# Cross-attention pipeline: moving the value projection, its evacuation and the context reload earlier in each step

A Trainium2 kernel in raw Bass, reviewed for correctness before it was run.

## The reference

~~~python
import numpy as np
import jax
import jax.numpy as jnp
def _softmax(x, axis=-1):
    return jax.nn.softmax(x, axis=axis)
def _gelu(x):
    return jax.nn.gelu(x, approximate=True)
def _silu(x):
    return jax.nn.silu(x)
def _sigmoid(x):
    return jax.nn.sigmoid(x)
def _layernorm(x, axis=-1, eps=1e-05):
    m = jnp.mean(x, axis=axis, keepdims=True)
    v = jnp.var(x, axis=axis, keepdims=True)
    return (x - m) / jnp.sqrt(v + eps)
def _scatter_add(tgt, idx, src, axis=0):
    return tgt.at[idx].add(src)
def _segment_sum(src, seg, n):
    return jax.ops.segment_sum(src, seg, n)
kernel_name = 'mk_decoder_postln_d1_seqx_r4_c05083'
def setup_inputs(seed: int=0):
    np.random.seed(seed)
    _w = jnp.asarray
    def _rec_inputs():
        import jax
        import jax.numpy as jnp
        _rk = jax.random.key(seed)
        x = -0.0002928 + 1 * jax.random.normal(jax.random.fold_in(_rk, 1), (16, 100, 256), jnp.float32)
        _lenS = 100 - jax.random.randint(jax.random.fold_in(_rk, 7), (16,), 0, max(1, 100 // 4) + 1, jnp.int32)
        _lenS2 = 361 - jax.random.randint(jax.random.fold_in(_rk, 8), (16,), 0, max(1, 361 // 4) + 1, jnp.int32)
        _ctx_1024P = jax.random.normal(jax.random.fold_in(_rk, 11), (16, 16, 256), jnp.float32)
        _ctx_1024c = jax.random.dirichlet(jax.random.fold_in(_rk, 511), 0.3 * jnp.ones((16,), jnp.float32), (16, 361))
        _ctx_1024t = jnp.einsum('bsk,bkd->bsd', _ctx_1024c, _ctx_1024P)
        _ctx_1024t = _ctx_1024t * jax.lax.rsqrt(jnp.mean(jnp.square(_ctx_1024t)) + 1e-12) * 0.953939
        ctx_1024 = -1.39393e-06 + 0.999914 * (_ctx_1024t + 0.3 * jax.random.normal(jax.random.fold_in(_rk, 611), (16, 361, 256), jnp.float32))
        return (x, ctx_1024)
    x, ctx_1024 = _rec_inputs()
    def _L0_attn_setup():
        import jax, jax.numpy as jnp
        import numpy as np
        B, L, D = (8, 512, 256)
        LEARNED = 64
        WINDOWS = (32.0, 64.0, 128.0, 256.0)
        def _forward(x, Wq, Wk, Wv, Wqkv, bqkv, Wop, W2, b2):
            dt = x.dtype
            Bs, Ls, Ds = x.shape
            windows = jnp.asarray(WINDOWS, dt)
            G = windows.shape[0]
            dh = Ds // G
            BIG = jnp.asarray(1e+18, dt)
            q_in = x @ Wq.T
            _k_unused = x @ Wk.T
            _v_unused = x @ Wv.T
            qkv = (q_in @ Wqkv.T + bqkv).reshape(Bs, Ls, 3, Ds)
            q = qkv[:, :, 0].reshape(Bs, Ls, G, dh)
            k = qkv[:, :, 1].reshape(Bs, Ls, G, dh)
            v = qkv[:, :, 2].reshape(Bs, Ls, G, dh)
            scale = jnp.asarray(1.0 / np.sqrt(Ls), dt)
            scores = jnp.einsum('blgd,bmgd->bglm', q, k) * scale
            h = jax.nn.relu(q_in) @ Wop.T
            dx = jax.nn.sigmoid(h @ W2.T + b2) * Ls
            dx_g = dx[:, None, :, :] + windows[None, :, None, None]
            idx = jnp.arange(Ls)
            dist = jnp.abs(idx[:, None] - idx[None, :]).astype(dt)
            win_mask = jnp.where(idx[None, :] < idx[:, None], BIG, dist)
            masked = jnp.where(win_mask[None, None] > dx_g, -BIG, scores)
            s2 = masked + scores
            attn = jax.nn.softmax(s2, axis=-1)
            out = jnp.einsum('bglm,bmgd->blgd', attn, v).reshape(Bs, Ls, Ds)
            return out
        key = jax.random.key(seed)
        ks = jax.random.split(key, 9)
        s = 0.02
        return {'x': jax.random.normal(ks[0], (B, L, D), jnp.float32), 'Wq': jax.random.normal(ks[1], (D, D), jnp.float32) * s, 'Wk': jax.random.normal(ks[2], (D, D), jnp.float32) * s, 'Wv': jax.random.normal(ks[3], (D, D), jnp.float32) * s, 'Wqkv': jax.random.normal(ks[4], (3 * D, D), jnp.float32) * s, 'bqkv': jnp.zeros((3 * D,), jnp.float32), 'Wop': jax.random.normal(ks[5], (LEARNED, D), jnp.float32) * s, 'W2': jax.random.normal(ks[6], (1, LEARNED), jnp.float32) * s, 'b2': jnp.zeros((1,), jnp.float32)}
    _L0_attn_all = _L0_attn_setup()
    _L0_attn_in = {k: v for k, v in _L0_attn_all.items() if k in ('Wq', 'Wk', 'Wv', 'Wqkv', 'bqkv', 'Wop', 'W2', 'b2')}
    del _L0_attn_all
    def _L0_xattn_setup():
        import jax, jax.numpy as jnp
        import numpy as np
        DIM = 256
        NUM_HEAD = 16
        DIM_HEAD = DIM // NUM_HEAD
        key = jax.random.key(seed)
        ks = jax.random.split(key, 11)
        B, S = (2, 512)
        s = 1.0 / np.sqrt(DIM)
        return {'query': jax.random.normal(ks[0], (B, S, DIM), jnp.float32), 'key': jax.random.normal(ks[1], (B, S, DIM), jnp.float32), 'value': jax.random.normal(ks[2], (B, S, DIM), jnp.float32), 'wq': jax.random.normal(ks[3], (DIM, DIM), jnp.float32) * s, 'bq': jax.random.normal(ks[4], (DIM,), jnp.float32) * s, 'wk': jax.random.normal(ks[5], (DIM, DIM), jnp.float32) * s, 'bk': jax.random.normal(ks[6], (DIM,), jnp.float32) * s, 'wv': jax.random.normal(ks[7], (DIM, DIM), jnp.float32) * s, 'bv': jax.random.normal(ks[8], (DIM,), jnp.float32) * s, 'wo': jax.random.normal(ks[9], (DIM, DIM), jnp.float32) * s, 'bo': jax.random.normal(ks[10], (DIM,), jnp.float32) * s}
    _L0_xattn_all = _L0_xattn_setup()
    _L0_xattn_in = {k: v for k, v in _L0_xattn_all.items() if k in ('wq', 'bq', 'wk', 'bk', 'wv', 'bv', 'wo', 'bo')}
    del _L0_xattn_all
    def _L0_ffn_setup():
        import jax, jax.numpy as jnp
        import numpy as np
        D, F, E, K = (256, 688, 8, 2)
        key = jax.random.key(seed)
        k0, k1, k2, k3, k4 = jax.random.split(key, 5)
        s = 0.02
        x = jax.random.normal(k0, (2, 128, D), jnp.float32)
        Ws = jax.random.normal(k1, (D, E), jnp.float32) * s
        bs = jnp.zeros((E,), jnp.float32)
        Wg = jax.random.normal(k2, (E, D, F), jnp.float32) * s
        Wu = jax.random.normal(k3, (E, D, F), jnp.float32) * s
        Wd = jax.random.normal(k4, (E, F, D), jnp.float32) * s
        return {'x': x, 'Ws': Ws, 'bs': bs, 'Wg': Wg, 'Wu': Wu, 'Wd': Wd}
    _L0_ffn_all = _L0_ffn_setup()
    _L0_ffn_in = {k: v for k, v in _L0_ffn_all.items() if k in ('Ws', 'bs', 'Wg', 'Wu', 'Wd')}
    del _L0_ffn_all
    return {'x': x, 'ctx_1024': ctx_1024, 'L0_attn_Wq': _L0_attn_in['Wq'], 'L0_attn_Wk': _L0_attn_in['Wk'], 'L0_attn_Wv': _L0_attn_in['Wv'], 'L0_attn_Wqkv': _L0_attn_in['Wqkv'], 'L0_attn_bqkv': _L0_attn_in['bqkv'], 'L0_attn_Wop': _L0_attn_in['Wop'], 'L0_attn_W2': _L0_attn_in['W2'], 'L0_attn_b2': _L0_attn_in['b2'], 'L0_xattn_wq': _L0_xattn_in['wq'], 'L0_xattn_bq': _L0_xattn_in['bq'], 'L0_xattn_wk': _L0_xattn_in['wk'], 'L0_xattn_bk': _L0_xattn_in['bk'], 'L0_xattn_wv': _L0_xattn_in['wv'], 'L0_xattn_bv': _L0_xattn_in['bv'], 'L0_xattn_wo': _L0_xattn_in['wo'], 'L0_xattn_bo': _L0_xattn_in['bo'], 'L0_ffn_Ws': _L0_ffn_in['Ws'], 'L0_ffn_bs': _L0_ffn_in['bs'], 'L0_ffn_Wg': _L0_ffn_in['Wg'], 'L0_ffn_Wu': _L0_ffn_in['Wu'], 'L0_ffn_Wd': _L0_ffn_in['Wd']}
def reference(x, ctx_1024, L0_attn_Wq, L0_attn_Wk, L0_attn_Wv, L0_attn_Wqkv, L0_attn_bqkv, L0_attn_Wop, L0_attn_W2, L0_attn_b2, L0_xattn_wq, L0_xattn_bq, L0_xattn_wk, L0_xattn_bk, L0_xattn_wv, L0_xattn_bv, L0_xattn_wo, L0_xattn_bo, L0_ffn_Ws, L0_ffn_bs, L0_ffn_Wg, L0_ffn_Wu, L0_ffn_Wd):
    import jax
    import jax.numpy as jnp
    def _L0_attn_ref(x, Wq, Wk, Wv, Wqkv, bqkv, Wop, W2, b2):
        import jax, jax.numpy as jnp
        import numpy as np
        B, L, D = (8, 512, 256)
        LEARNED = 64
        WINDOWS = (32.0, 64.0, 128.0, 256.0)
        def _forward(x, Wq, Wk, Wv, Wqkv, bqkv, Wop, W2, b2):
            dt = x.dtype
            Bs, Ls, Ds = x.shape
            windows = jnp.asarray(WINDOWS, dt)
            G = windows.shape[0]
            dh = Ds // G
            BIG = jnp.asarray(1e+18, dt)
            q_in = x @ Wq.T
            _k_unused = x @ Wk.T
            _v_unused = x @ Wv.T
            qkv = (q_in @ Wqkv.T + bqkv).reshape(Bs, Ls, 3, Ds)
            q = qkv[:, :, 0].reshape(Bs, Ls, G, dh)
            k = qkv[:, :, 1].reshape(Bs, Ls, G, dh)
            v = qkv[:, :, 2].reshape(Bs, Ls, G, dh)
            scale = jnp.asarray(1.0 / np.sqrt(Ls), dt)
            scores = jnp.einsum('blgd,bmgd->bglm', q, k) * scale
            h = jax.nn.relu(q_in) @ Wop.T
            dx = jax.nn.sigmoid(h @ W2.T + b2) * Ls
            dx_g = dx[:, None, :, :] + windows[None, :, None, None]
            idx = jnp.arange(Ls)
            dist = jnp.abs(idx[:, None] - idx[None, :]).astype(dt)
            win_mask = jnp.where(idx[None, :] < idx[:, None], BIG, dist)
            masked = jnp.where(win_mask[None, None] > dx_g, -BIG, scores)
            s2 = masked + scores
            attn = jax.nn.softmax(s2, axis=-1)
            out = jnp.einsum('bglm,bmgd->blgd', attn, v).reshape(Bs, Ls, Ds)
            return out
        return _forward(x, Wq, Wk, Wv, Wqkv, bqkv, Wop, W2, b2)
    def _L0_xattn_ref(query, key, value, wq, bq, wk, bk, wv, bv, wo, bo):
        import jax, jax.numpy as jnp
        import numpy as np
        DIM = 256
        NUM_HEAD = 16
        DIM_HEAD = DIM // NUM_HEAD
        B, S, _ = query.shape
        def proj(x, w, b):
            y = x @ w.T + b
            return y.reshape(B, -1, NUM_HEAD, DIM_HEAD).transpose(0, 2, 1, 3)
        Q = proj(query, wq, bq).astype(jnp.float32)
        K = proj(key, wk, bk).astype(jnp.float32)
        V = proj(value, wv, bv).astype(jnp.float32)
        energy = jnp.einsum('bhqd,bhkd->bhqk', Q, K) / np.sqrt(DIM_HEAD).astype(np.float32)
        attn = jax.nn.softmax(energy, axis=-1)
        out = jnp.einsum('bhqk,bhkd->bhqd', attn, V)
        out = out.transpose(0, 2, 1, 3).reshape(B, S, DIM)
        return out @ wo.T + bo
    def _L0_ffn_ref(x, Ws, bs, Wg, Wu, Wd):
        import jax, jax.numpy as jnp
        import numpy as np
        D, F, E, K = (256, 688, 8, 2)
        b, n, d = x.shape
        xt = x.reshape(-1, d)
        logits = xt @ Ws + bs
        topk_w, topk_idx = jax.lax.top_k(logits, K)
        topk_w = jax.nn.softmax(topk_w, axis=-1)
        combine = jnp.sum(jax.nn.one_hot(topk_idx, E, dtype=xt.dtype) * topk_w[..., None], axis=1)
        g = jnp.einsum('td,edf->tef', xt, Wg)
        u = jnp.einsum('td,edf->tef', xt, Wu)
        h = jax.nn.silu(g) * u
        y = jnp.einsum('tef,efd->ted', h, Wd)
        out = jnp.einsum('ted,te->td', y, combine)
        return out.reshape(b, n, d)
    x = _layernorm(x + _L0_attn_ref(x, L0_attn_Wq, L0_attn_Wk, L0_attn_Wv, L0_attn_Wqkv, L0_attn_bqkv, L0_attn_Wop, L0_attn_W2, L0_attn_b2), axis=-1)
    x = _layernorm(x + _L0_xattn_ref(x, ctx_1024, ctx_1024, L0_xattn_wq, L0_xattn_bq, L0_xattn_wk, L0_xattn_bk, L0_xattn_wv, L0_xattn_bv, L0_xattn_wo, L0_xattn_bo), axis=-1)
    x = _layernorm(x + _L0_ffn_ref(x, L0_ffn_Ws, L0_ffn_bs, L0_ffn_Wg, L0_ffn_Wu, L0_ffn_Wd), axis=-1)
    return x
_drawn_inputs = setup_inputs
def setup_inputs(seed=0):
    import zlib
    import numpy as np
    out = dict(_drawn_inputs(seed))
    spreads = {'L0_attn_bqkv': (0.0, 0.1), 'L0_ffn_bs': (0.0, 0.799)}
    factors = {'L0_attn_Wop': 8.0,
     'L0_attn_W2': 8.0,
     'L0_xattn_bq': 4.609,
     'L0_xattn_bk': 8.0,
     'L0_ffn_Ws': 3.382,
     'L0_ffn_Wg': 2.913,
     'L0_ffn_Wu': 2.882,
     'L0_ffn_Wd': 2.877}
    for name, (base, spread) in spreads.items():
        noise = np.random.default_rng([zlib.crc32(name.encode()), seed]).standard_normal(out[name].shape)
        drawn = base * np.exp(spread * noise) if base else spread * noise
        out[name] = jnp.asarray(drawn.astype(out[name].dtype))
    for name, factor in factors.items():
        out[name] = (out[name] * factor).astype(out[name].dtype)
    return out
~~~

## The kernel before

This version passed the check below.

Parts that the change does not touch are left out, as marked.

~~~python
from contextlib import ExitStack
import numpy as np
import concourse.bass as bass
from concourse import mybir
F32 = mybir.dt.float32
BF16 = mybir.dt.bfloat16
U32 = mybir.dt.uint32
I32 = mybir.dt.int32
ALU = mybir.AluOpType
ACT = mybir.ActivationFunctionType
AX_X = mybir.AxisListType.X
P = 128
NB, L, D = 16, 100, 256
T = NB * L
KC = D // P
EPS = 1e-5
G, DG = 4, 64
WINDOWS = (32.0, 64.0, 128.0, 256.0)
NW = sum(w < L - 1 for w in WINDOWS)
PAIRS = NB // 2
BIG = 1e18
CTX = 361
H, DH = 16, 16
NCH = 3
CH = (CTX - 1) // NCH
CM = CH + 1
KQ = CTX + L
SLOTS = 6
PARTS = 3
SR = SLOTS * DH
VW = DH + 1
VC = 32
HG = P // VC
NG = H // HG
HH = H // 2
MR = PARTS * HH
MS = slice(SR, SR + MR)
E, F = 8, 688
TILES = (2 * T) // P + E - 1
FH = F // 2
FC = (F + P - 1) // P
FR = F - (FC - 1) * P
# ... lines 43 to 58 left out
def wait(eng, sem, count):
    if not isinstance(count, int) or count > 0:
        eng.wait_ge(sem, count)
def stand(eng, waits_met):
    eng.sem_inc(waits_met, 1)
def self_attention(nc, ps, ident, x, xT, wqT, wqkvT, bqk, bqkv, wop, w2T, b2, wg, wu, WG, WU, cross,
                   x1d, x1Td):
    with ExitStack() as ctx:
        def sb(name, shape, dt=F32):
            return ctx.enter_context(nc.sbuf_tensor(name, shape, dt))
        def sem(name):
            return ctx.enter_context(nc.semaphore(name))
# ... lines 71 to 115 left out
        qk_mm, qk_ev = sem("qk_mm"), sem("qk_ev")
        v_mm, v_ev = sem("v_mm"), sem("v_ev")
        dx_mm, dx_ev, thr_step, mask_ok = sem("dx_mm"), sem("dx_ev"), sem("thr_step"), sem("mask_ok")
        s_mm, s2_step, s2_ok, p_ok = sem("s_mm"), sem("s2_step"), sem("s2_ok"), sem("p_ok")
# ... lines 120 to 125 left out
        B_QIN, B_QK, B_V, B_S, B_PV = 0, 1, 3, 4, 6
        N_W = 5 * 16
        with nc.Block() as block:
# ... lines 129 to 178 left out
            def _(pool):
# ... lines 180 to 207 left out
                def rstd_of(g):
                    pool.wait_ge(mv_ok, 2 * g + 2)
                    stand(pool, pool_stands)
                    pool.tensor_scalar(ve[:, :], mv[:, :, 1], EPS, None, ALU.add).then_inc(ve_ok, 1)
                    pool.wait_ge(ve_ok, g + 1)
# ... lines 213 to 219 left out
            def _(pe):
# ... lines 221 to 229 left out
                def qk(g, half):
# ... lines 231 to 238 left out
                    mm.then_inc(qk_mm, 1)
                def values(g):
                    wait(pe, xT_ev, g - 2)
                    for u in range(2):
                        for k in range(KC):
                            mm = pe.matmul(ps[0:L, B_V, u * D:(u + 1) * D], qinT[:, k, u * L:(u + 1) * L],
                                           wqkv_sb[:, k, 2 * D:3 * D], start=(k == 0), stop=(k == KC - 1))
                    mm.then_inc(v_mm, 1)
                def learned_window(g):
                    pe.wait_ge(r_ok, g + 1)
# ... lines 249 to 294 left out
                qk(0, 1)
                values(0)
                pe.wait_ge(w_in, N_W)
                for k in range(KC):
# ... lines 299 to 304 left out
                def step(g, first=False):
                    q_in(g)
                    qk(g, 0)
                    qk(g, 1)
                    values(g)
                    turn_probs(g - 1)
                    learned_window(g)
# ... lines 312 to 326 left out
            def _(act):
# ... lines 328 to 345 left out
                def v_out(g):
                    act.wait_ge(v_mm, g + 1)
                    wait(act, pv_mm, 2 * g)
                    act.activation(va[:, :, :, 0:DG], ps[0:L, B_V, :].rearrange("p (u h d) -> p u h d", u=2, h=G),
# ... lines 350 to 403 left out
            def _(dve):
# ... lines 405 to 412 left out
                def normalise(g):
                    for u in range(2):
# ... lines 415 to 426 left out
                        if u == 0:
                            wait(dve, rstd_ok, g)
                        stand(dve, dve_stands)
                        dve.bn_aggr(mv[:, u, :], stats[:, u, :]).then_inc(mv_ok, 1)
                def apply(g):
# ... lines 432 to 484 left out
class CrossOperands:
    def __init__(self, nc, ctx, ctxT, wqT, wkT, wvT, woT, bqk, bv, bo, ws):
        def sb(name, shape):
            return ctx.enter_context(nc.sbuf_tensor(name, shape, F32))
# ... lines 489 to 497 left out
        self.st = [ctx.enter_context(nc.sbuf_tensor(f"st{u}", [SR + MR, H, KQ], BF16)) for u in range(2)]
# ... lines 499 to 518 left out
def cross_attention(nc, ps, ident, ctxT, cross, x1d, x1Td, x2d, accd, LG):
    with ExitStack() as ctx:
        def sb(name, shape, dt=F32):
            return ctx.enter_context(nc.sbuf_tensor(name, shape, dt))
        def sem(name):
            return ctx.enter_context(nc.semaphore(name))
# ... lines 525 to 530 left out
        mhalf = sb("mhalf2", [L, 1])
        x1T_sb = sb("x1T_sb", [P, KC, L])
        x1_sb = sb("x1_sb", [L, D])
        x1b = sb("x1b", [L, D])
        kf = sb("kf", [P, KC, KQ])
        rf = sb("rf", [P, KC, KQ])
        parts = [sb(f"parts{u}", [P, KC, SLOTS, KQ], BF16) for u in range(2)]
        pr = sb("cpr", [CM, 2 * HG, NCH * L])
        oT = sb("oT", [P, NG, L])
        mx = sb("cmx", [L, 2, HH])
        mxr = sb("mxr", [L, 2, HH])
        mxp = sb("mxp", [L, 2, SR + MR], BF16)
        rc = sb("crc", [L, H, 1])
        at = sb("at", [L, D])
        atT = sb("atT", [P, KC, L])
        xr = sb("cxr", [L, D])
        stats = sb("cstats", [L, 6])
        mv = sb("cmv", [L, 2])
        ve = sb("cve", [L, 1])
        rstd = sb("crstd", [L, 1])
        x2 = sb("x2", [L, D])
        x2T = sb("x2T", [P, KC, L])
        names = ("ones_set c_step c_mm c_ok kf_set x1T_in x1_in k_mm q_mm k_ev q_ev k1_ok r_ok k2_ok k3_ok "
                 "v_mm v_ev s_mm max_ok t_mm exp_ok pv_mm oT_ev o_mm rc_ok at_ok aT_mm aT_ev wo_mm x1b_ok wo_rd st_ok mv_ok "
                 "ve_ok rstd_ok x2_ok x2_out x2T_mm x2T_ev lg_mm lg_ev").split()
        (ones_set, c_step, c_mm, c_ok, kf_set, x1T_in, x1_in, k_mm, q_mm, k_ev, q_ev, k1_ok, r_ok, k2_ok,
         k3_ok, v_mm, v_ev, s_mm, max_ok, t_mm, exp_ok, pv_mm, oT_ev, o_mm, rc_ok, at_ok, aT_mm, aT_ev, wo_mm, x1b_ok,
         wo_rd, st_ok, mv_ok, ve_ok, rstd_ok, x2_ok, x2_out, x2T_mm, x2T_ev, lg_mm, lg_ev) = [sem("c_" + n) for n in names]
        dve_stands, pool_stands, sp_stands = sem("c_dve_stands"), sem("c_pool_stands"), sem("c_sp_stands")
        cx_in = [sem(f"cx_in{u}") for u in range(2)]
        kq_in = [sem(f"kq_in{u}") for u in range(2)]
        mxp_step = [sem(f"mxp_step{u}") for u in range(2)]
        mxp_ok = [sem(f"mxp_ok{u}") for u in range(2)]
        mT_mm = [sem(f"mT_mm{u}") for u in range(2)]
        mT_ev = [sem(f"mT_ev{u}") for u in range(2)]
        B_S, B_T, B_O, M0, M1, M2 = 0, 2, 4, 5, 6, 7
        def steps(emit, eng):
            def one(b, lo):
                emit(b, 0 <= lo + 2 < NB, 0 <= lo + 1 < NB, 0 <= lo < NB, 0 <= lo - 1 < NB, lo + 3 < NB)
            for b in (-2, -1, 0, 1):
                one(Step(0, b), b)
            with eng.Fori(0, (NB - 6) // 2) as i:
                for c in (2, 3):
                    one(Step(i, c), c)
            for b in range(NB - 4, NB + 1):
                one(Step(0, b), b)
        with nc.Block() as block:
            @block.sync
            def _(sp):
                def load_ctx(b):
                    sp.dma_start(cx[b.par][:, :, :], ctxT[bass.ds(b.n, 1), :, :, :].rearrange("o p k c -> p (o k) c"))\
                        .then_inc(cx_in[b.par], 16)
                def load_x1T(b):
                    sp.dma_start(x1T_sb[:, :, :], x1Td[bass.ds(b.n, 1), :, :, :].rearrange("o p k l -> p (o k) l"))\
                        .then_inc(x1T_in, 16)
                def load_x1(b):
                    sp.dma_start(x1_sb[:, :], x1d[bass.ds(b.n, 1), :, :].rearrange("o l d -> (o l) d")).then_inc(x1_in, 16)
                load_x1T(Step(0, 0))
                def stack(b, half):
                    hs = slice(half * HH, (half + 1) * HH)
                    src = parts[b.par]
                    wait(sp, kq_in[half], 16 * SLOTS * b.n)
                    for s in range(SLOTS):
                        sp.dma_start(st[b.par][s:SR:SLOTS, hs, :], src[:, half, s, :]).then_inc(kq_in[half], 16)
                def emit(b, kq, s, t, tail, more):
                    if kq and more:
                        sp.wait_ge(q_mm, b.n + 3)
                        load_x1T(b + 3)
                    if kq:
                        sp.wait_ge(k3_ok, 2 * b.n + 5)
                        stand(sp, sp_stands)
                        wait(sp, t_mm, H * b.n + HH)
                        stand(sp, sp_stands)
                        stack(b + 2, 0)
                    if s and more:
                        sp.wait_ge(v_mm, 2 * b.n + 4)
                        stand(sp, sp_stands)
                        load_ctx(b + 3)
                    if t:
                        wait(sp, x1b_ok, b.n)
                        load_x1(b)
                    if tail:
                        sp.wait_ge(x2_ok, b.n)
                        for dst in (x2d, accd):
                            sp.dma_start(dst[bass.ds((b.n - 1) * L, L), :], x2[:, :]).then_inc(x2_out, 16)
                    if kq:
                        sp.wait_ge(k3_ok, 2 * b.n + 6)
                        stand(sp, sp_stands)
                        wait(sp, t_mm, H * b.n + H)
                        stand(sp, sp_stands)
                        stack(b + 2, 1)
                steps(emit, sp)
                sp.wait_ge(x2_out, 32 * NB)
            @block.gpsimd
            def _(pool):
                pool.memset(mhalf[:, :], -0.5).then_inc(ones_set, 1)
                pool.memset(mxp[:, :, 0:SR], 0.0).then_inc(ones_set, 1)
                pool.tensor_scalar_mul(negid[:, :], ident[0:L, 0:L], -1.0).then_inc(ones_set, 1)
                def part(half, r):
                    return mxp[:, half, SR + r * HH:SR + (r + 1) * HH]
                def split_maximum(b, half):
                    pool.wait_ge(max_ok, H * b.n + HH * (half + 1))
                    wait(pool, mT_mm[half], b.n)
                    stand(pool, pool_stands)
                    pool.tensor_copy(part(half, 0), mx[:, half, :]).then_inc(mxp_step[half], 1)
                    pool.wait_ge(mxp_step[half], 3 * b.n + 1)
                    pool.tensor_tensor(mxr[:, half, :], mx[:, half, :], part(half, 0),
                                       ALU.subtract).then_inc(mxp_step[half], 1)
                    pool.wait_ge(mxp_step[half], 3 * b.n + 2)
                    stand(pool, pool_stands)
                    pool.tensor_copy(part(half, 1), mxr[:, half, :]).then_inc(mxp_step[half], 1)
                    pool.wait_ge(mxp_step[half], 3 * b.n + 3)
                    pool.tensor_tensor(part(half, 2), mxr[:, half, :], part(half, 1),
                                       ALU.subtract).then_inc(mxp_ok[half], 1)
                def emit(b, kq, s, t, tail, more):
                    if t:
                        split_maximum(b, 1)
                    if tail:
                        pool.wait_ge(x1_in, 16 * b.n)
                        wait(pool, wo_rd, b.n - 1)
                        pool.wait_ge(c_ok, 1)
                        pool.tensor_tensor(x1b[:, :], x1_sb[:, :], cbc[:, :], ALU.add).then_inc(x1b_ok, 1)
                    if s:
                        split_maximum(b + 1, 0)
                    if tail:
                        pool.wait_ge(mv_ok, b.n)
                        stand(pool, pool_stands)
                        pool.tensor_scalar(ve[:, :], mv[:, 1:2], EPS, None, ALU.add).then_inc(ve_ok, 1)
                        pool.wait_ge(ve_ok, b.n)
                        pool.tensor_tensor(rstd[:, :], ve[:, :], mhalf[:, :], ALU.pow).then_inc(rstd_ok, 1)
                steps(emit, pool)
            @block.tensor
            def _(pe):
                pe.wait_ge(ones_set, 3)
                pe.wait_ge(c_step, 2)
                for k in range(KC):
                    mm = pe.matmul(ps[0:L, B_O, 0:D], bvr[:, k, :], wo_sb[:, k, :], start=(k == 0), stop=(k == KC - 1))
                mm.then_inc(c_mm, 1)
                pe.wait_ge(c_ok, 1)
                def query_scores(b, h):
                    half, hh = divmod(h, HH)
                    if hh == 0:
                        pe.wait_ge(kq_in[half], 16 * SLOTS * (b.n + 1))
                    wait(pe, max_ok, H * b.n + h - 1)
                    pe.matmul(ps[0:L, B_S + h % 2, 0:CTX], st[b.par][0:SR, h, CTX:KQ], st[b.par][0:SR, h, 0:CTX],
                              start=True, stop=True).then_inc(s_mm, 1)
# ... lines 677 to 699 left out
                    pe.wait_ge(mxp_ok[half], b.n + 1)
                    bank = M1
                    if half == 0:
                        pe.wait_ge(v_ev, 2 * b.n + 1)
                    else:
                        bank = M2
                        wait(pe, lg_ev, b.n - 1)
                    pe.matmul(ps[0:SR + MR, bank, 0:L], mxp[:, half, :],
                              negid[:, :], start=True, stop=True).then_inc(mT_mm[half], 1)
                def keys(b, m):
                    if m == 0:
                        wait(pe, cx_in[b.par], 16 * b.half)
                        wait(pe, x2T_ev, b.n - 3)
                    else:
                        wait(pe, mT_ev[0], b.n - 1)
                    for k in range(KC):
                        mm = pe.matmul(ps[:, M0 + m, 0:CTX], wk_sb[:, k, m * P:(m + 1) * P], cx[b.par][:, k, :],
                                       start=(k == 0), stop=(k == KC - 1))
                    mm.then_inc(k_mm, 1)
                def queries(b):
                    pe.wait_ge(x1T_in, 16 * (b.n + 1))
                    wait(pe, mT_ev[1], b.n - 1)
                    for m in range(KC):
                        for k in range(KC):
                            mm = pe.matmul(ps[:, M2, m * L:(m + 1) * L], wq_sb[:, k, m * P:(m + 1) * P],
                                           x1T_sb[:, k, :], start=(k == 0), stop=(k == KC - 1))
                    mm.then_inc(q_mm, 1)
                def values(b, c):
                    bank, o = (M1, c * D) if c < 2 else (M2, 0)
                    for k in range(KC):
                        mm = pe.matmul(ps[0:CM, bank, o:o + D], cx[b.par][:, k, c * CH:c * CH + CM], wv_sb[:, k, :],
                                       start=(k == 0), stop=(k == KC - 1))
                    if c > 0:
                        mm.then_inc(v_mm, 1)
                def emit(b, kq, s, t, tail, more):
                    if kq and not t:
                        wait(pe, q_ev, b.n + 2)
                        keys(b + 2, 0)
                        keys(b + 2, 1)
                        queries(b + 2)
                    for h in range(H):
                        if s:
                            query_scores(b + 1, h)
                        if t:
                            key_scores(b, h)
                        if h == 0:
                            if tail:
                                weigh_values(b - 1, NG - 1)
                            if kq and t:
                                keys(b + 2, 0)
                        if h == 0 and t:
                            turn_maximum(b, 1)
                        if h == 1 and kq and t:
                            keys(b + 2, 1)
                        if h == 2 and kq and t:
                            queries(b + 2)
                        if h == 2 and tail:
                            pe.wait_ge(oT_ev, b.n)
                            if kq:
                                pe.wait_ge(k_ev, 2 * b.n + 5)
                            for g in range(NG):
                                mm = pe.transpose(ps[0:L, M0, g * P:(g + 1) * P], oT[:, g, :], ident[:, :])
                            mm.then_inc(o_mm, 1)
                        if h == 5 and tail:
                            pe.wait_ge(at_ok, b.n)
                            for k in range(KC):
                                mm = pe.transpose(ps[:, M0, k * L:(k + 1) * L], at[:, k * P:(k + 1) * P], ident[0:L, 0:L])
                            mm.then_inc(aT_mm, 1)
                        if h == 5 and s:
                            pe.wait_ge(k_ev, 2 * b.n + 6 if kq else 2 * NB)
                            if b.c >= 0:
                                wait(pe, mT_ev[0], b.n + 1)
                            values(b + 1, 0)
                        if h == 7 and s:
                            values(b + 1, 1)
                        if h == 9 and s:
                            if kq:
                                pe.wait_ge(q_ev, b.n + 3)
                            elif t:
                                pe.wait_ge(mT_ev[1], b.n + 1)
                            values(b + 1, 2)
                        if h == 6 and tail:
                            pe.wait_ge(aT_ev, b.n)
                            for k in range(KC):
                                mm = pe.matmul(ps[0:L, M0, 0:D], atT[:, k, :], wo_sb[:, k, :],
                                               start=(k == 0), stop=(k == KC - 1))
                            mm.then_inc(wo_mm, 1)
                        if h == 13 and tail:
                            pe.wait_ge(x2_ok, b.n)
                            for k in range(KC):
                                mm = pe.transpose(ps[:, M0, k * L:(k + 1) * L], x2[:, k * P:(k + 1) * P], ident[0:L, 0:L])
                            mm.then_inc(x2T_mm, 1)
                        if h == 11 and s:
                            turn_maximum(b + 1, 0)
                        if h == 15 and tail:
                            pe.wait_ge(x2T_ev, b.n)
                            if s:
                                pe.wait_ge(v_ev, 2 * b.n + 4)
                            elif t:
                                pe.wait_ge(mT_ev[1], b.n + 1)
                            for k in range(KC):
                                mm = pe.matmul(ps[0:L, M2, 0:E], x2T[:, k, :], ws_sb[:, k, :],
                                               start=(k == 0), stop=(k == KC - 1))
                            mm.then_inc(lg_mm, 1)
                        if t and h > 0 and h % HG == 0:
                            weigh_values(b, h // HG - 1)
                steps(emit, pe)
            @block.scalar
            def _(act):
                act.wait_ge(ones_set, 3)
                act.mul(bq4[:, :], bqk_sb[:, 0:KC], 1.0 / np.sqrt(DH)).then_inc(c_step, 1)
                act.wait_ge(c_ok, 1)
                def maximum_out(b, half):
                    act.wait_ge(mT_mm[half], b.n + 1)
                    bank = M1 if half == 0 else M2
                    act.activation(st[b.par][MS, half * HH:(half + 1) * HH, CTX:KQ],
                                   ps[MS, bank, 0:L].unsqueeze(1).to_broadcast([MR, HH, L]), ACT.Copy).then_inc(mT_ev[half], 1)
                def keys_out(b, m):
                    act.wait_ge(k_mm, 2 * b.n + m + 1)
                    wait(act, r_ok, 2 * b.n)
                    act.activation(kf[:, m, 0:CTX], ps[:, M0 + m, 0:CTX], ACT.Identity,
                                   bias=bqk_sb[:, KC + m:KC + m + 1]).then_inc(k_ev, 1)
                def emit(b, kq, s, t, tail, more):
                    for h in range(H):
                        if t:
                            act.wait_ge(t_mm, H * b.n + h + 1)
                            if h % HG == 0:
                                wait(act, pv_mm, NG * b.n + h // HG - 1)
                            act.activation(pr[:, h % (2 * HG), :], ps[0:CM, B_T + h % 2, 0:NCH * L], ACT.Exp).then_inc(exp_ok, 1)
                        if h == 0 and kq:
                            keys_out(b + 2, 0)
                        if h == 0 and tail:
                            act.wait_ge(pv_mm, NG * b.n)
                            act.activation(oT[:, :, :], ps[:, B_O, 0:NG * L].rearrange("p (g l) -> p g l", g=NG),
                                           ACT.Copy).then_inc(oT_ev, 1)
                        if h == 0 and t:
                            maximum_out(b, 1)
                        if h == 1 and kq:
                            keys_out(b + 2, 1)
                        if h == 2 and kq:
                            act.wait_ge(q_mm, b.n + 3)
                            for m in range(KC):
                                cp = act.activation(kf[:, m, CTX:KQ], ps[:, M2, m * L:(m + 1) * L], ACT.Identity,
                                                    bias=bq4[:, m:m + 1], scale=1.0 / np.sqrt(DH))
                            cp.then_inc(q_ev, 1)
                        if h == 5 and tail:
                            act.wait_ge(aT_mm, b.n)
                            act.activation(atT[:, :, :], ps[:, M0, 0:KC * L].rearrange("p (k l) -> p k l", k=KC),
                                           ACT.Copy).then_inc(aT_ev, 1)
                        if h in (4, 6) and kq:
                            m = (h - 4) // 2
                            pt = parts[b.par][:, m, :, :]
                            act.wait_ge(k1_ok, 2 * b.n + 5 + m)
                            act.activation(pt[:, 0:3:2, 0:CTX], pt[:, 4:5, 0:CTX].to_broadcast([P, 2, CTX]), ACT.Copy)
                            act.activation(pt[:, 3:6:2, CTX:KQ], pt[:, 4:5, CTX:KQ].to_broadcast([P, 2, L]), ACT.Copy)
                        if h in (5, 7) and kq:
                            m = (h - 5) // 2
                            pt = parts[b.par][:, m, :, :]
                            act.wait_ge(r_ok, 2 * b.n + 5 + m)
                            act.activation(pt[:, 1:4:2, 0:CTX], rf[:, m:m + 1, 0:CTX].to_broadcast([P, 2, CTX]), ACT.Copy)
                            act.activation(pt[:, 1:3, CTX:KQ], rf[:, m:m + 1, CTX:KQ].to_broadcast([P, 2, L]),
                                           ACT.Copy).then_inc(k2_ok, 1)
                        if h == 8 and s:
                            act.wait_ge(v_mm, 2 * b.n + 3)
                            wait(act, pv_mm, NG * b.n)
                            act.activation(va[(b + 1).par][:, 0:2, :, 0:DH],
                                           ps[0:CM, M1, :].rearrange("p (c h d) -> p c h d", c=2, h=H),
                                           ACT.Copy).then_inc(v_ev, 1)
                        if h == 10 and s:
                            act.wait_ge(v_mm, 2 * b.n + 4)
                            act.activation(va[(b + 1).par][:, 2, :, 0:DH],
                                           ps[0:CM, M2, 0:D].rearrange("p (h d) -> p h d", h=H),
                                           ACT.Copy).then_inc(v_ev, 1)
                        if h == 12 and s:
                            maximum_out(b + 1, 0)
                        if h == 13 and tail:
                            act.wait_ge(x2T_mm, b.n)
                            act.activation(x2T[:, :, :], ps[:, M0, 0:KC * L].rearrange("p (k l) -> p k l", k=KC),
                                           ACT.Copy).then_inc(x2T_ev, 1)
                        if h == 15 and tail:
                            act.wait_ge(lg_mm, b.n)
                            act.activation(LG[:, bass.ds(b.n - 1, 1), :], ps[0:L, M2, 0:E].unsqueeze(1),
                                           ACT.Copy).then_inc(lg_ev, 1)
                steps(emit, act)
            @block.vector
            def _(dve):
                dve.tensor_copy(bvr[:, :, :], bv_sb[:, :].unsqueeze(2).to_broadcast([P, KC, L])).then_inc(c_step, 1)
                dve.wait_ge(c_mm, 1)
                dve.tensor_tensor(cbc[:, :], ps[0:L, B_O, 0:D], bo_bc[:, :], ALU.add).then_inc(c_ok, 1)
                def first_part(b, m):
                    dve.wait_ge(k_ev, 2 * b.n + 2)
                    dve.wait_ge(q_ev, b.n + 1)
                    wait(dve, kq_in[m], 16 * SLOTS * (b.n - 1))
                    dve.tensor_copy(parts[b.par][:, m, 4, :], kf[:, m, :]).then_inc(k1_ok, 1)
                def rest(b, m):
                    dve.wait_ge(k1_ok, 2 * b.n + 1 + m)
                    dve.tensor_tensor(rf[:, m, :], kf[:, m, :], parts[b.par][:, m, 4, :], ALU.subtract).then_inc(r_ok, 1)
                def third_part(b, m):
                    dve.wait_ge(k2_ok, 2 * b.n + 1 + m)
                    for slot, one, c in ((5, 3, slice(0, CTX)), (0, 1, slice(CTX, KQ))):
                        k3 = dve.tensor_tensor(parts[b.par][:, m, slot, c], rf[:, m, c], parts[b.par][:, m, one, c],
                                               ALU.subtract)
                    k3.then_inc(k3_ok, 1)
                SPLIT_AT = {3: lambda b: first_part(b, 0), 4: lambda b: rest(b, 0), 5: lambda b: first_part(b, 1),
                            6: lambda b: rest(b, 1), 7: lambda b: third_part(b, 0), 12: lambda b: third_part(b, 1)}
                def emit(b, kq, s, t, tail, more):
                    if kq and not t:
                        for split in SPLIT_AT.values():
                            split(b + 2)
                    for h in range(H):
                        if s:
                            half, hh = divmod(h, HH)
                            dve.wait_ge(s_mm, H * b.n + H + h + 1)
                            if hh == 0:
                                wait(dve, mxp_ok[half], b.n + 1)
                            dve.tensor_reduce(mx[:, half, hh:hh + 1], ps[0:L, B_S + h % 2, 0:CTX], AX_X,
                                              ALU.max).then_inc(max_ok, 1)
                        if h == 2 and tail:
                            pv = ps[0:L, M0, :].rearrange("p (h w) -> p h w", h=H)
                            dve.wait_ge(o_mm, b.n)
                            dve.reciprocal(rc[:, :, :], pv[:, :, DH:VW]).then_inc(rc_ok, 1)
                            dve.wait_ge(rc_ok, b.n)
                            wait(dve, aT_mm, b.n - 1)
                            dve.tensor_tensor(at[:, :].rearrange("p (h d) -> p h d", h=H), pv[:, :, 0:DH],
                                              rc[:, :, :].to_broadcast([L, H, DH]), ALU.mult).then_inc(at_ok, 1)
                        if kq and t and h in SPLIT_AT:
                            SPLIT_AT[h](b + 2)
                        if h == 8 and tail:
                            dve.wait_ge(wo_mm, b.n)
                            dve.wait_ge(x1b_ok, b.n)
                            dve.tensor_tensor(xr[:, :], ps[0:L, M0, 0:D], x1b[:, :], ALU.add).then_inc(wo_rd, 1)
                        if h == 9 and tail:
                            dve.wait_ge(wo_rd, b.n)
                            dve.bn_stats(stats[:, :], xr[:, :]).then_inc(st_ok, 1)
                            dve.wait_ge(st_ok, b.n)
                            wait(dve, rstd_ok, b.n - 1)
                            stand(dve, dve_stands)
                            dve.bn_aggr(mv[:, :], stats[:, :]).then_inc(mv_ok, 1)
                        if h == 11 and tail:
# ... lines 939 to 944 left out
def experts(nc, ps, ident, LG, bs, wd, WG, WU, x2d, accd, out):
    with ExitStack() as ctx:
        def sb(name, shape, dt=F32):
            return ctx.enter_context(nc.sbuf_tensor(name, shape, dt))
        def sem(name):
            return ctx.enter_context(nc.semaphore(name))
        NBH = 2 * NB
        QN = NBH // 4
        JT = (T + P - 1) // P
        WD = sb("WD", [P, FC, E, D])
# ... lines 955 to 964 left out
        M = sb("M", [L, NB, E])
# ... lines 966 to 969 left out
        step = sb("step", [L, JT])
        more = sb("more", [L, E, JT])
        off = [sb(f"off{u}", [L, 2 * E]) for u in range(2)]
        off128 = sb("off128", [L, E])
# ... lines 974 to 1019 left out
        B_G, B_U, B_H, B_Y, B_X = 0, 2, 4, 6, 7
        N_CONST = 11
        QB = NB // 4
# ... lines 1023 to 1030 left out
        with nc.Block() as block:
# ... lines 1032 to 1048 left out
            def _(pool):
# ... lines 1050 to 1066 left out
                def gather(t):
                    wait(pool, xT_mm, t.n - 1)
                    stand(pool, pool_stands)
                    pool.tensor_copy(gi[:, t.par:t.par + 1].bitcast(I32), gat[:, bass.ds(t.n, 1)]).then_inc(gi_ok, 1)
                    pool.wait_ge(gi_ok, t.n + 1)
                    stand(pool, pool_stands)
                    pool.indirect_dma_start(xs[:, t.par, :], None, x2d,
                                            bass.IndirectOffsetOnAxis(ap=gi[:, t.par:t.par + 1], axis=0))\
                        .then_inc(xs_in[t.par], 16)
                def add_rows(t):
                    wait(pool, added, 16 * t.n)
                    stand(pool, pool_stands)
                    pool.tensor_copy(si[:, t.par:t.par + 1].bitcast(I32), sca[:, bass.ds(t.n, 1)]).then_inc(si_ok, 1)
                    pool.wait_ge(si_ok, t.n + 1)
                    pool.wait_ge(y_ok, t.n + 1)
                    stand(pool, pool_stands)
                    pool.indirect_dma_start(accd, bass.IndirectOffsetOnAxis(ap=si[:, t.par:t.par + 1], axis=0),
                                            y[:, t.par, :], None, compute_op=ALU.add, bounds_check=last_token,
# ... lines 1085 to 1215 left out
            def _(dve):
# ... lines 1217 to 1243 left out
                HB = NB // 2
# ... lines 1245 to 1250 left out
                total = run[a][:, HB + NB - 1, :]
                link(dve.tensor_tensor(more[:, :, :], total.unsqueeze(2).to_broadcast([L, E, JT]),
                                       step[:, :].unsqueeze(1).to_broadcast([L, E, JT]), ALU.is_gt))
                link(dve.tensor_reduce(off[0][:, E:], more[:, :, :], AX_X, ALU.add))
                o = 0
                for sh in (1, 2, 4):
# ... lines 1257 to 1334 left out
def decoder_layer(nc, x, xT, ctxT, sa_wqT, sa_wqkvT, sa_bqk, sa_bqkv, sa_wop, sa_w2T, sa_b2, wqT, wkT, wvT, woT, bqk, bv,
                  bo, ws, bs, wg, wu, wd, out):
    x1d = nc.dram_tensor("x1d", (NB, L, D), F32, kind="Internal").ap()
    x1Td = nc.dram_tensor("x1Td", (NB, P, KC, L), F32, kind="Internal").ap()
    x2d = nc.dram_tensor("x2d", (T, D), F32, kind="Internal").ap()
    accd = nc.dram_tensor("accd", (T, D), F32, kind="Internal").ap()
    with ExitStack() as ctx:
        ps = ctx.enter_context(nc.psum_tensor("ps", [P, 8, 512], F32))
        ident = ctx.enter_context(nc.sbuf_tensor("ident", [P, P], F32))
        LG = ctx.enter_context(nc.sbuf_tensor("LG", [L, NB, E], F32))
        WG = ctx.enter_context(nc.sbuf_tensor("WG", [P, KC, E, F], F32))
        WU = ctx.enter_context(nc.sbuf_tensor("WU", [P, KC, E, F], F32))
# ... lines 1347 to 1352 left out
def kernel(**inputs):
# ... lines 1354 to 1388 left out
    for name, v in lay.items():
        v = np.ascontiguousarray(v)
        arrays["in_" + name] = v
        args[name] = nc.dram_tensor("in_" + name, v.shape, mybir.dt.from_np(v.dtype), kind="ExternalInput").ap()
    out = nc.dram_tensor("out", (NB, L, D), F32, kind="ExternalOutput").ap()
# ... lines 1394 to 1397 left out
~~~

## The change

The cross-attention block is a software pipeline. Step b builds keys and queries for batch b+2, query scores and values for b+1, key scores for b, and the output tail for b-1. The change issues the three value matmul chunks at heads 3, 5 and 7 in place of 5, 7 and 9, and moves their two ScalarE evacuations from heads 8 and 10 to heads 6 and 8. With the value matmuls done sooner, the context buffer is free sooner, so the sync engine reloads it before it stacks the first half of the next keys and queries.

~~~diff
--- before.py
+++ after.py
@@ -595,18 +595,18 @@
                 def emit(b, kq, s, t, tail, more):
                     if kq and more:
                         sp.wait_ge(q_mm, b.n + 3)
                         load_x1T(b + 3)
+                    if s and more:
+                        sp.wait_ge(v_mm, 2 * b.n + 4)
+                        stand(sp, sp_stands)
+                        load_ctx(b + 3)
                     if kq:
                         sp.wait_ge(k3_ok, 2 * b.n + 5)
                         stand(sp, sp_stands)
                         wait(sp, t_mm, H * b.n + HH)
                         stand(sp, sp_stands)
                         stack(b + 2, 0)
-                    if s and more:
-                        sp.wait_ge(v_mm, 2 * b.n + 4)
-                        stand(sp, sp_stands)
-                        load_ctx(b + 3)
                     if t:
                         wait(sp, x1b_ok, b.n)
                         load_x1(b)
                     if tail:
@@ -764,16 +764,16 @@
                             pe.wait_ge(at_ok, b.n)
                             for k in range(KC):
                                 mm = pe.transpose(ps[:, M0, k * L:(k + 1) * L], at[:, k * P:(k + 1) * P], ident[0:L, 0:L])
                             mm.then_inc(aT_mm, 1)
-                        if h == 5 and s:
+                        if h == 3 and s:
                             pe.wait_ge(k_ev, 2 * b.n + 6 if kq else 2 * NB)
                             if b.c >= 0:
                                 wait(pe, mT_ev[0], b.n + 1)
                             values(b + 1, 0)
+                        if h == 5 and s:
+                            values(b + 1, 1)
                         if h == 7 and s:
-                            values(b + 1, 1)
-                        if h == 9 and s:
                             if kq:
                                 pe.wait_ge(q_ev, b.n + 3)
                             elif t:
                                 pe.wait_ge(mT_ev[1], b.n + 1)
@@ -858,15 +858,15 @@
                             act.wait_ge(r_ok, 2 * b.n + 5 + m)
                             act.activation(pt[:, 1:4:2, 0:CTX], rf[:, m:m + 1, 0:CTX].to_broadcast([P, 2, CTX]), ACT.Copy)
                             act.activation(pt[:, 1:3, CTX:KQ], rf[:, m:m + 1, CTX:KQ].to_broadcast([P, 2, L]),
                                            ACT.Copy).then_inc(k2_ok, 1)
-                        if h == 8 and s:
+                        if h == 6 and s:
                             act.wait_ge(v_mm, 2 * b.n + 3)
                             wait(act, pv_mm, NG * b.n)
                             act.activation(va[(b + 1).par][:, 0:2, :, 0:DH],
                                            ps[0:CM, M1, :].rearrange("p (c h d) -> p c h d", c=2, h=H),
                                            ACT.Copy).then_inc(v_ev, 1)
-                        if h == 10 and s:
+                        if h == 8 and s:
                             act.wait_ge(v_mm, 2 * b.n + 4)
                             act.activation(va[(b + 1).par][:, 2, :, 0:DH],
                                            ps[0:CM, M2, 0:D].rearrange("p (h d) -> p h d", h=H),
                                            ACT.Copy).then_inc(v_ev, 1)
~~~

## The check

The check is the build for the chip, then a run in the instruction-level simulator with its race detector on. The run must end, and the outputs must be finite and agree with the reference within bounds. The ways it can end:

A. it passes
B. a data race: two accesses to the same memory (SBUF, PSUM or DRAM) that nothing orders, a PSUM bank conflict among them
C. a semaphore race: a wait that different increments can meet, or an increment or clear that is not ordered with a wait and can change what the wait sees
D. deadlock or hang: instructions wait on each other for ever, whether the build finds the cycle, the simulator stops, or the run times out
E. NaN or inf turns up in an output or on the way
F. wrong values: finite, but they differ from the reference by more than the check allows
G. a read of memory that was never written or still holds another tile's data, or an access out of bounds
H. the build refuses the kernel: no space, an operand or instruction that the hardware rules do not allow, or a check of the builder such as low-precision accumulation
I. the chip stops the program with an error

## The review, before the run

Arithmetic and layouts are untouched; only program order moves. The risks are therefore ordering on reused buffers and cycles between the in-order engine streams.

**Closed by code**
- `cx`: `load_ctx(b + 3)` overwrites the buffer of b+1. It still follows `sp.wait_ge(v_mm, 2 * b.n + 4)`, the last value chunk of b+1. `keys(b+1)` ran a step earlier on the same engine.
- M1: `values(b + 1, 0)` still waits for `k_ev` 2b+6 (keys of b+2 evacuated) and for `mT_ev[0]`. `turn_maximum(b + 1, 0)` at head 11 waits for `v_ev` 2(b+1)+1.
- M2: `values(b + 1, 2)` keeps `q_ev` b+3, or `mT_ev[1]` when `kq` is off. The logits matmul at head 15 waits for `v_ev` 2b+4.
- M0 users (output transposes, `wo`, `x2T`) are unchanged.
- `va`: `wait(act, pv_mm, NG * b.n)` still guards the first value copy.
- Counts: two `v_mm` and two `v_ev` per batch, as before; each has one incrementing engine.
- `st`: the stack keeps its `k3_ok`, `t_mm` and `kq_in` waits.
- SP order: the stack now sits behind `v_mm` 2b+4. In steady state that is PE head 7, right after the `key_scores(b, 7)` that `t_mm` needs. Nothing PE does up to head 7 of step b needs the stack of b+2, so this adds no cycle.

**Steady state (t on)**
DVE spreads the splits over its heads, with `third_part(b, 1)` at head 12. ScalarE's wait at head 6 needs PE head 5, which needs maxima only up to head 3. DVE reaches those without needing ScalarE head 7. No cycle.

**Prologue step b = -1: the place that deserves least trust**
Here `kq` and `s` are true and `t` is false. DVE runs `if kq and not t:` and performs every entry of `SPLIT_AT` for batch 1 before its head loop. With numbers:

- DVE: the last split, `third_part(1, 1)`, executes `dve.wait_ge(k2_ok, 2 * b.n + 1 + m)`, which is `k2_ok >= 4`. Step -2 gave 2. ScalarE gives the third at head 5 and the fourth at head 7 of step -1. DVE issues no `max_ok` in this step until then.
- ScalarE: at head 6 it now meets `act.wait_ge(v_mm, 2 * b.n + 3)`, which is `v_mm >= 1`. This precedes head 7. The old place, head 8, came after both `k2_ok` increments.
- PE: `v_mm` becomes 1 at `values(0, 1)`, now at head 5. Chunk 0 does not increment. PE must first pass `query_scores(0, 2)`, whose `wait(pe, max_ok, H * b.n + h - 1)` is `max_ok >= 1`.
- `max_ok` 1 comes from DVE's first `tensor_reduce` of this step, behind the splits.

The cycle is: PE at head 2 waits for DVE (`max_ok`), DVE in `third_part(1, 1)` waits for ScalarE (`k2_ok` 4), and ScalarE at head 6 waits for PE (`v_mm` 1). Each stream is in order and no other engine increments these three semaphores. PE does not reach even its moved value chunks at heads 3 and 5. SP then stays at `v_mm >= 2`.

Negative counts do not remove the waits. `b.n` is a plain integer in the prologue, and 1, 4 and 1 are all positive. `pv_mm` is skipped, but it plays no part. Step -2 has `s` off, so it does not meet the cycle and step -1 is reached.

No numerics or uninitialised read is newly exposed, because the block stops before batch 0 has scores beyond head 1. The Trainium skill's page "Debugging Trainium Hangs" names this shape first: an unsatisfiable set of semaphore waits.

Chances: A 2%, B 1%, C 1%, D 94%, E 0%, F 1%, G 0%, H 1%, I 0%.
Forecast: D

## The result

The version deadlocked.

~~~text
DeadlockException: Deadlock detected!
simulate(): machine quiescent with 58 timeline(s) still parked — deadlock:
  core 0 I-1232: parked on SemWait { wait: SyncWait { sync_type: semaphore, id: 166, ant_name: Some("c_max_ok"), wait_mode: sem_ge_imm, wait_value: Some(8), wait_reg: None }, receive_overhead_ns: 8 }
  core 0 I-1561: parked on DeviceAcquire { device: Engine { engine: PE, component: WAIT_STAGE }, role: OTHER, parts: DeviceParts { mask: 65535, mode: 0 } }
  core 0 I-1561: parked on SemWait { wait: SyncWait { sync_type: semaphore, id: 166, ant_name: Some("c_max_ok"), wait_mode: sem_ge_imm, wait_value: Some(1), wait_reg: None }, receive_overhead_ns: 29 }
  core 0 I-1563: parked on DeviceAcquire { device: Engine { engine: PE, component: WAIT_STAGE }, role: OTHER, parts: DeviceParts { mask: 65535, mode: 0 } }
  core 0 I-1565: parked on DeviceAcquire { device: Engine { engine: PE, component: WAIT_STAGE }, role: OTHER, parts: DeviceParts { mask: 65535, mode: 0 } }
  core 0 I-1566: parked on DeviceAcquire { device: Engine { engine: PE, component: WAIT_STAGE }, role: OTHER, parts: DeviceParts { mask: 65535, mode: 0 } }
  core 0 I-1568: parked on DeviceAcquire { device: Engine { engine: PE, component: WAIT_STAGE }, role: OTHER, parts: DeviceParts { mask: 65535, mode: 0 } }
  core 0 I-1570: parked on DeviceAcquire { device: Engine { engine: PE, component: WAIT_STAGE }, role: OTHER, parts: DeviceParts { mask: 65535, mode: 0 } }
  core 0 I-1571: parked on DeviceAcquire { device: Engine { engine: PE, component: WAIT_STAGE }, role: OTHER, parts: DeviceParts { mask: 65535, mode: 0 } }
  core 0 I-1572: parked on DeviceAcquire { device: Engine { engine: PE, component: WAIT_STAGE }, role: OTHER, parts: DeviceParts { mask: 65535, mode: 0 } }
  core 0 I-1579: parked on DeviceAcquire { device: Engine { engine: PE, component: ISSUE_QUEUE }, role: OTHER, parts: DeviceParts { mask: 65535, mode: 0 } }
  core 0 I-3329: parked on SemWait { wait: SyncWait { sync_type: semaphore, id: 163, ant_name: Some("c_v_mm"), wait_mode: sem_ge_imm, wait_value: Some(1), wait_reg: None }, receive_overhead_ns: 8 }
  core 0 I-3331: parked on DeviceAcquire { device: Engine { engine: Activation, component: WAIT_STAGE }, role: OTHER, parts: DeviceParts { mask: 65535, mode: 0 } }
  core 0 I-3332: parked on DeviceAcquire { device: Engine { engine: Activation, component: WAIT
~~~

## The repair

A later version passed the same check. Against the failing version:

~~~diff
--- before.py
+++ after.py
@@ -853,25 +853,25 @@
                             act.activation(pt[:, 0:3:2, 0:CTX], pt[:, 4:5, 0:CTX].to_broadcast([P, 2, CTX]), ACT.Copy)
                             act.activation(pt[:, 3:6:2, CTX:KQ], pt[:, 4:5, CTX:KQ].to_broadcast([P, 2, L]), ACT.Copy)
                         if h in (5, 7) and kq:
                             m = (h - 5) // 2
                             pt = parts[b.par][:, m, :, :]
                             act.wait_ge(r_ok, 2 * b.n + 5 + m)
                             act.activation(pt[:, 1:4:2, 0:CTX], rf[:, m:m + 1, 0:CTX].to_broadcast([P, 2, CTX]), ACT.Copy)
                             act.activation(pt[:, 1:3, CTX:KQ], rf[:, m:m + 1, CTX:KQ].to_broadcast([P, 2, L]),
                                            ACT.Copy).then_inc(k2_ok, 1)
-                        if h == 6 and s:
+                        if h == 8 and s:
                             act.wait_ge(v_mm, 2 * b.n + 3)
                             wait(act, pv_mm, NG * b.n)
                             act.activation(va[(b + 1).par][:, 0:2, :, 0:DH],
                                            ps[0:CM, M1, :].rearrange("p (c h d) -> p c h d", c=2, h=H),
                                            ACT.Copy).then_inc(v_ev, 1)
-                        if h == 8 and s:
+                        if h == 10 and s:
                             act.wait_ge(v_mm, 2 * b.n + 4)
                             act.activation(va[(b + 1).par][:, 2, :, 0:DH],
                                            ps[0:CM, M2, 0:D].rearrange("p (h d) -> p h d", h=H),
                                            ACT.Copy).then_inc(v_ev, 1)
                         if h == 12 and s:
                             maximum_out(b + 1, 0)
                         if h == 13 and tail:
                             act.wait_ge(x2T_mm, b.n)
                             act.activation(x2T[:, :, :], ps[:, M0, 0:KC * L].rearrange("p (k l) -> p k l", k=KC),
~~~

## Which parts matter

Each of these was run through the same check:

- only the part of the repair at lines 862 to 862 (from `if h == 6 and s:`) of the failing version: passed the check
- only the part of the repair at lines 868 to 868 (from `if h == 8 and s:`) of the failing version: deadlocked, as before

## Why

The fault is in the ScalarE stream. The failing version has `if h == 6 and s:` followed by `act.wait_ge(v_mm, 2 * b.n + 3)`. At head 6 this wait stands in front of the head-7 turn of `if h in (5, 7) and kq:`, whose last copy ends in `.then_inc(k2_ok, 1)`. In the passing version the wait stood at head 8, behind both increments of `k2_ok`.

The order matters in pipeline step b = -1, where `kq` and `s` hold and `t` does not. The three streams, each in code order:

- **VectorE.** `if kq and not t:` runs all of `SPLIT_AT` for batch 1 before the head loop. The last entry, `third_part(b, 1)`, has `dve.wait_ge(k2_ok, 2 * b.n + 1 + m)`. With b.n = 1 and m = 1 that is 4. The first `tensor_reduce` that increments `max_ok` comes after it.
- **ScalarE.** Step -2 leaves `k2_ok` at 2, and head 5 of step -1 makes it 3. At head 6 the moved copy waits for `v_mm` of at least 2·(-1)+3 = 1. The fourth `k2_ok` is at head 7, behind this wait.
- **TensorE.** `query_scores(0, 2)` has `wait(pe, max_ok, H * b.n + h - 1)`, which is 0+2-1 = 1. The first increment of `v_mm` is in `values(b + 1, 1)` at head 5, because chunk 0 does not increment. It is behind the `max_ok` wait.

So VectorE waits for ScalarE's head 7, ScalarE waits for TensorE's head 5, and TensorE waits for VectorE's first maximum.

The tool prints two sides of this cycle: a PE instruction on `c_max_ok` at 1, and `c_v_mm` at 1 with Activation instructions queued after it. The entry for `c_max_ok` at 8 matches GpSimd's `split_maximum` for batch 0, half 0 (16·0 + 8·1). It is a victim and not part of the cycle. I-1561, the PE instruction on `c_max_ok` at 1, also has a `DeviceAcquire` entry of its own; the other printed `DeviceAcquire` entries are later instructions on PE and Activation.

The repair moves the first value copy back to head 8. In step -1 ScalarE then gives the fourth `k2_ok` before it asks for `v_mm`. VectorE leaves the splits and starts the maxima. TensorE passes head 2 and reaches its value chunks. This removes the cycle; nothing is silenced.

The runs of the parts decide between the two lines:

- Restoring only line 862 passed. Both copies then sit at head 8 in their written order.
- Restoring only line 868 deadlocked as before, since the head-6 wait remains.

The move of the second copy from 8 to 10 is therefore not needed for the check.

The other moves of the change have nothing to do with the fault. TensorE's chunks at heads 3, 5 and 7 and the earlier `load_ctx(b + 3)` both remain in the versions that passed. The earlier chunks do not help either, because TensorE stops at head 2, before all of them.

The printed tool text is cut off. VectorE's wait on `k2_ok` does not appear in it and is read from the code. Most of the 58 parked timelines are not shown.

## On a chip

Yes, the same three in-order streams would wait on each other for ever on a chip, and the execute would end in a timeout. This rests on the code's semaphore counts and on the Trainium skill's page "Debugging Trainium Hangs", which names an unsatisfiable set of semaphore waits as a cause of a hang; a run on a chip is not run.

## The review in hindsight

The review was right in letter and cause. The deciding step was to leave the steady state, where it found no cycle, and work out step b = -1 separately, because VectorE's `if kq and not t:` puts every split before the head loop there. It then put numbers on all three waits: `k2_ok >= 4`, `v_mm >= 1` and `max_ok >= 1`. The tool text shows the last two exactly.

It also noted that chunk 0 does not increment `v_mm`, and that TensorE stops at head 2 before its moved chunks. That is why issuing the matmuls earlier could not save the earlier evacuation. Its judgement that the SP reorder "adds no cycle" agrees with the runs, since that reorder stays in the versions that passed.

## What to carry to other kernels

When a wait moves earlier in one engine's in-order stream, list the increments it now stands in front of, and follow each to its waiter. Do this separately for every prologue and epilogue step, because a branch such as `if kq and not t:` can give another engine a different order there from the one in the steady loop. Moving the producer earlier as well does not help if the producer is blocked before its new place.
